# Q/K projection jobs interleaved by head group, with the stacking of Q/K parts and its semaphores split per group

A Trainium2 kernel in raw Bass, reviewed for correctness before it was run.

## The reference

~~~python
import numpy as np
import jax
import jax.numpy as jnp
def _softmax(x, axis=-1):
    return jax.nn.softmax(x, axis=axis)
def _gelu(x):
    return jax.nn.gelu(x, approximate=True)
def _silu(x):
    return jax.nn.silu(x)
def _sigmoid(x):
    return jax.nn.sigmoid(x)
def _layernorm(x, axis=-1, eps=1e-05):
    m = jnp.mean(x, axis=axis, keepdims=True)
    v = jnp.var(x, axis=axis, keepdims=True)
    return (x - m) / jnp.sqrt(v + eps)
def _scatter_add(tgt, idx, src, axis=0):
    return tgt.at[idx].add(src)
def _segment_sum(src, seg, n):
    return jax.ops.segment_sum(src, seg, n)
kernel_name = 'mk_adj_resnorm_d1_adj_r2_406f9f'
def setup_inputs(seed: int=0):
    np.random.seed(seed)
    _w = jnp.asarray
    def _rec_inputs():
        import jax
        import jax.numpy as jnp
        _gk = jax.random.key(seed)
        x = -0.0001538 + 1 * jax.random.normal(jax.random.fold_in(_gk, 1), (32, 256, 384), jnp.float32)
        _a = jax.random.bernoulli(jax.random.fold_in(_gk, 2), 0.0078125, (32, 256, 256))
        _af = _a.astype(jnp.float32)
        _af = _af * jax.random.uniform(jax.random.fold_in(_gk, 3), (32, 256, 256), jnp.float32, 0.05, 0.999992)
        adj = _af
        return (x, adj)
    x, adj = _rec_inputs()
    def _L0_gnn_setup():
        import jax, jax.numpy as jnp
        import numpy as np
        B, N, D, H = (8, 512, 384, 12)
        HD = D // H
        def _split_heads(x):
            b, n, _ = x.shape
            return x.reshape(b, n, H, HD).transpose(0, 2, 1, 3)
        key = jax.random.key(seed)
        ks = jax.random.split(key, 10)
        input_graph = jax.random.normal(ks[0], (B, N, D), dtype=jnp.float32)
        u = jax.random.uniform(ks[1], (B, N, N), dtype=jnp.float32)
        keep = jax.random.uniform(ks[2], (B, N, N)) < 0.15
        adj = jnp.where(keep, u, 0.0)
        s = 1.0 / np.sqrt(D)
        Wq = jax.random.normal(ks[3], (D, D), dtype=jnp.float32) * s
        bq = jnp.zeros((D,), dtype=jnp.float32)
        Wk = jax.random.normal(ks[4], (D, D), dtype=jnp.float32) * s
        bk = jnp.zeros((D,), dtype=jnp.float32)
        Wv = jax.random.normal(ks[5], (D, D), dtype=jnp.float32) * s
        bv = jnp.zeros((D,), dtype=jnp.float32)
        beta = jnp.asarray(0.1, dtype=jnp.float32)
        return {'input_graph': input_graph, 'adj': adj, 'Wq': Wq, 'bq': bq, 'Wk': Wk, 'bk': bk, 'Wv': Wv, 'bv': bv, 'beta': beta}
    _L0_gnn_all = _L0_gnn_setup()
    _L0_gnn_in = {k: v for k, v in _L0_gnn_all.items() if k in ('Wq', 'bq', 'Wk', 'bk', 'Wv', 'bv', 'beta')}
    del _L0_gnn_all
    return {'x': x, 'adj': adj, 'L0_gnn_Wq': _L0_gnn_in['Wq'], 'L0_gnn_bq': _L0_gnn_in['bq'], 'L0_gnn_Wk': _L0_gnn_in['Wk'], 'L0_gnn_bk': _L0_gnn_in['bk'], 'L0_gnn_Wv': _L0_gnn_in['Wv'], 'L0_gnn_bv': _L0_gnn_in['bv'], 'L0_gnn_beta': _L0_gnn_in['beta']}
def reference(x, adj, L0_gnn_Wq, L0_gnn_bq, L0_gnn_Wk, L0_gnn_bk, L0_gnn_Wv, L0_gnn_bv, L0_gnn_beta):
    import jax
    import jax.numpy as jnp
    def _L0_gnn_ref(input_graph, adj, Wq, bq, Wk, bk, Wv, bv, beta):
        import jax, jax.numpy as jnp
        import numpy as np
        B, N, D, H = (8, 512, 384, 12)
        HD = D // H
        def _split_heads(x):
            b, n, _ = x.shape
            return x.reshape(b, n, H, HD).transpose(0, 2, 1, 3)
        q = _split_heads(input_graph @ Wq + bq)
        k = _split_heads(input_graph @ Wk + bk)
        v = _split_heads(input_graph @ Wv + bv)
        scores = jnp.einsum('bhqd,bhkd->bhqk', q, k) / jnp.sqrt(jnp.asarray(HD, input_graph.dtype))
        adj_e = adj[:, None, :, :]
        scores = scores + beta * adj_e
        scores = jnp.where(adj_e > 0, scores, jnp.asarray(-9000000000000000.0, scores.dtype))
        probs = jax.nn.softmax(scores, axis=-1)
        out = jnp.einsum('bhqk,bhkd->bhqd', probs, v)
        return out.transpose(0, 2, 1, 3).reshape(input_graph.shape[0], input_graph.shape[1], D)
    x = _layernorm(x + _L0_gnn_ref(x, adj, L0_gnn_Wq, L0_gnn_bq, L0_gnn_Wk, L0_gnn_bk, L0_gnn_Wv, L0_gnn_bv, L0_gnn_beta), axis=-1)
    return x
_drawn_inputs = setup_inputs
def setup_inputs(seed=0):
    import zlib
    import numpy as np
    out = dict(_drawn_inputs(seed))
    spreads = {'L0_gnn_bq': (0.0, 0.322), 'L0_gnn_bk': (0.0, 0.8), 'L0_gnn_bv': (0.0, 0.1)}
    factors = {}
    for name, (base, spread) in spreads.items():
        noise = np.random.default_rng([zlib.crc32(name.encode()), seed]).standard_normal(out[name].shape)
        drawn = base * np.exp(spread * noise) if base else spread * noise
        out[name] = jnp.asarray(drawn.astype(out[name].dtype))
    for name, factor in factors.items():
        out[name] = (out[name] * factor).astype(out[name].dtype)
    return out
~~~

## The kernel before

This version passed the check below.

~~~python
from contextlib import ExitStack
import concourse.bass as bass
from concourse import mybir
F32 = mybir.dt.float32
F32R = mybir.dt.float32r
I32 = mybir.dt.int32
ALU = mybir.AluOpType
ACT = mybir.ActivationFunctionType
P = 128
PAIRED = ((0, 0), (0, 1), (1, 0))
PARTS = len(PAIRED)
MASKED = -9.0e15
BIG = 3.0e38
EPS = 1e-5
RSQRT_SEED = 0x5F3759DF
NEWTON = 3
DMA = 16
def graph_attention_program(nc, x, adj, wq, bq, wk, bk, wv, bv, beta, out):
    B, N, D = x.shape
    HD = 32
    H = D // HD
    T = N // P
    C = D // P
    G = D // P
    J = P // HD
    STEPS = H
    NS = 3
    AHEAD = NS
    NH = 3
    NT = 2
    NP = 8
    JOB = [(kind, g) for kind in "QK" for g in range(G)] + [("X", 0), ("V", 0), ("X", 1), ("V", 1), ("X", 2)]
    JOBS = len(JOB)
    assert JOBS == 2 * G + T + C
    V_DONE = JOB.index(("V", T - 1))
    LOWS = 2 * G + C
    KV = 2 * G
    EXPS = T * H
    PAIRS = B // 2
    x_v = x.rearrange("b (t p) d -> b p t d", p=P)
    adj_v = adj.rearrange("b (t p) k -> b p t k", p=P)
    out_v = out.rearrange("b (t p) d -> b p t d", p=P)
    ctx = ExitStack()
    with ctx:
        def sb(name, shape, dt=F32):
            return ctx.enter_context(nc.sbuf_tensor(name, shape, dt))
        def sem(name):
            return ctx.enter_context(nc.semaphore(name))
        w_raw = sb("w_raw", [P, 3, C, D])
        w_high = sb("w_high", [P, 3, C, D], F32R)
        w_low = sb("w_low", [P, 3, C, D], F32R)
        qk_bias = sb("qk_bias", [P, 2, G])
        bv_row = sb("bv_row", [P, D])
        beta_col = sb("beta_col", [P, 1])
        ident = sb("ident", [P, P])
        x_sb = sb("x_sb", [P, 2, T, D])
        adj_sb = sb("adj_sb", [P, 2, T, N])
        adj_beta = sb("adj_beta", [P, T, N])
        not_edge = sb("not_edge", [P, T, N])
        bias_sb = sb("bias_sb", [P, 2, T, N])
        x_res = sb("x_res", [P, 2, T, D])
        xt_high = sb("xt_high", [P, 2, C, N], F32R)
        xt_low = sb("xt_low", [P, 2, C, N], F32R)
        qk_parts = sb("qk_parts", [P, 2, 4, G, N], F32R)
        stack = sb("stack", [P, 2, 2, J, G, N], F32R)
        v_sb = sb("v_sb", [P, 2, T, D])
        neg_scores = sb("neg_scores", [P, T * NH, N])
        neg_max = sb("neg_max", [P, 2, T, H])
        probs = sb("probs", [P, T * NH, N])
        row_sum = sb("row_sum", [P, 2, T, H])
        inv_sum = sb("inv_sum", [P, 2, T, H])
        probs_t = sb("probs_t", [P, NP, T, N])
        heads_t = sb("heads_t", [P, N])
        att = sb("att", [P, 2, T, D])
        y_sb = sb("y_sb", [P, T, D])
        stats = sb("stats", [P, T, 6])
        mean_var = sb("mean_var", [P, T, 2])
        var_eps = sb("var_eps", [P, T])
        half_bits = sb("half_bits", [P, T], I32)
        rstd = sb("rstd", [P, T])
        nt_a = sb("nt_a", [P, T])
        nt_b = sb("nt_b", [P, T])
        nt_c = sb("nt_c", [P, T])
        shift = sb("shift", [P, T])
        last_y = sb("last_y", [P, T, D])
        last_stats = sb("last_stats", [P, T, 6])
        last_mean_var = sb("last_mean_var", [P, T, 2])
        last_half = sb("last_half", [P, T], I32)
        last_var, last_rstd, last_a, last_b, last_c, last_shift = (
            sb(f"last_{name}", [P, T]) for name in ("var", "rstd", "a", "b", "c", "shift"))
        o_sb = sb("o_sb", [P, 2, T, D])
        def bank(name):
            return ctx.enter_context(nc.psum_tensor(name, [P, 512], F32))
        s_bank = [bank(f"s_bank{n}") for n in range(NS)]
        t_bank = [bank(f"t_bank{n}") for n in range(NT)]
        o_bank = bank("o_bank")
        j_bank = [bank(f"j_bank{n}") for n in range(2)]
        first_bank = [*j_bank, t_bank[0]]
        assert len(first_bank) == C
        w_in = [sem(f"w_in{n}") for n in range(3)]
        small_in = sem("small_in")
        x_in = [sem(f"x_in{n}") for n in range(2)]
        adj_in = [sem(f"adj_in{n}") for n in range(2)]
        stacked = [sem(f"stacked{j}") for j in range(J)]
        out_done = [sem(f"out_done{n}") for n in range(2)]
        ident_zero = sem("ident_zero")
        ident_ready = sem("ident_ready")
        w_scaled = sem("w_scaled")
        w_high_ready = sem("w_high_ready")
        w_low_ready = sem("w_low_ready")
        scores_ready = sem("scores_ready")
        turned = sem("turned")
        group_ready = sem("group_ready")
        group_turned = sem("group_turned")
        job_ready = sem("job_ready")
        max_ready = sem("max_ready")
        probs_t_v = sem("probs_t_v")
        probs_t_a = sem("probs_t_a")
        low_ready = sem("low_ready")
        high_ready = sem("high_ready")
        exp_ready = sem("exp_ready")
        heads_t_ready = sem("heads_t_ready")
        inv_ready = sem("inv_ready")
        att_ready = sem("att_ready")
        not_edge_ready = sem("not_edge_ready")
        stats_ready = sem("stats_ready")
        moments_ready = sem("moments_ready")
        half_ready = sem("half_ready")
        adj_beta_ready = sem("adj_beta_ready")
        bias_ready = sem("bias_ready")
        res_ready = sem("res_ready")
        y_ready = sem("y_ready")
        var_ready = sem("var_ready")
        chain = sem("chain")
        normed = sem("normed")
        last_chain = sem("last_chain")
        last_normed = sem("last_normed")
        passed_v, passed_p, passed_s = sem("passed_v"), sem("passed_p"), sem("passed_s")
        CHAIN = 4 * NEWTON + 2
        def count(i, par, each, more):
            return i * (2 * each) + (par * each + more)
        def wait(eng, s, value):
            if not (isinstance(value, int) and value <= 0):
                eng.wait_ge(s, value)
        def take_wait(eng, s):
            eng.sem_inc(s, 1)
        def is_last(i, par):
            return isinstance(i, int) and i == PAIRS - 1 and par == 1
        def is_tail(i):
            return isinstance(i, int) and i == PAIRS - 1
        def has_job(i, par, k):
            return JOB[k][0] != "X" or not is_last(i, par)
        def has_low(k):
            return JOB[k][0] != "V"
        def job_count(i, par, k):
            return count(i, par, JOBS, C + (sum(has_job(i, par, n) for n in range(k + 1)) if k >= 0 else k + 1))
        def low_count(i, par, k):
            if k >= 0:
                done = sum(has_job(i, par, n) and has_low(n) for n in range(k + 1))
            else:
                done = -sum(has_low(n) for n in range(JOBS + k + 1, JOBS))
            return count(i, par, LOWS, C + done)
        def jobs_at(i, par, h):
            if h == -1:
                h, i, par = H - 1, i - 1 + par, 1 - par
            if h == H - 1:
                return () if is_tail(i) else ((i + 1, par, 0),)
            k = h + 1
            if k >= JOBS or is_last(i, par) or not has_job(i + par, 1 - par, k):
                return ()
            return ((i + par, 1 - par, k),)
        def walk(eng, batch):
            batch(0, 0)
            batch(0, 1)
            with eng.Fori(1, PAIRS - 1) as i:
                batch(i, 0)
                batch(i, 1)
            batch(PAIRS - 1, 0)
            batch(PAIRS - 1, 1)
        def by_scalar(h):
            return h % 3 == 1
        def copied(n):
            if n < 0:
                v, a = copied(n + H)
                return v - copied(H)[0], a - copied(H)[1]
            a = sum(by_scalar(h) for h in range(n))
            return n - a, a
        def copy_slot_free(eng, i, par, h):
            done = (par * H + h - NP) // J + 1 - par * G
            wait(eng, group_ready, count(i, par, G, done))
        block = ctx.enter_context(nc.Block())
        @block.sync
        def _(sp):
            def load_w(n):
                sp.dma_start(w_raw[:, n, :, :], (wq, wk, wv)[n].rearrange("(c p) n -> p c n", p=P)).then_inc(w_in[n], DMA)
            def held(value):
                return value if isinstance(value, int) else sp.snap(value)
            def load_x(i, par):
                sp.dma_start(x_sb[:, par, :, :], x_v[2 * i + par]).then_inc(x_in[par], DMA)
            def load_adj(i, par):
                sp.dma_start(adj_sb[:, par, :, :], adj_v[2 * i + par]).then_inc(adj_in[par], DMA)
            load_x(0, 0)
            load_w(0)
            with nc.allow_non_contiguous_dma("a few small biases"):
                for n, b in enumerate((bq, bk)):
                    sp.dma_start(qk_bias[:, n, :], b.rearrange("(g p) -> p g", p=P)).then_inc(small_in, DMA)
                sp.dma_start(bv_row[:, :], bv.rearrange("(a d) -> a d", a=1).to_broadcast([P, D])).then_inc(small_in, DMA)
                sp.dma_start(beta_col[:, :], beta.to_broadcast([P, 1])).then_inc(small_in, DMA)
            load_w(1)
            load_x(0, 1)
            load_w(2)
            load_adj(0, 0)
            load_adj(0, 1)
            def stack_parts(i, par):
                multiplied = held(count(i, par, STEPS, -STEPS))
                wait(sp, low_ready, low_count(i, par, KV - 1))
                take_wait(sp, passed_s)
                wait(sp, scores_ready, multiplied)
                for j in range(J):
                    for n, (q_part, k_part) in enumerate(PAIRED):
                        src = qk_parts[HD * j:HD * (j + 1), par, q_part:2 + k_part + 1:2 + k_part - q_part, :, :]
                        sp.dma_start(stack[HD * n:HD * (n + 1), par, :, j, :, :].bitcast(F32),
                                     src.bitcast(F32)).then_inc(stacked[j], DMA)
            def store(i, par):
                wait(sp, normed, count(i, par, T, T))
                sp.dma_start(out_v[2 * i + par], o_sb[:, par, :, :]).then_inc(out_done[par], DMA)
            stack_parts(0, 0)
            def batch(i, par):
                first = isinstance(i, int) and i == 0
                jobs, batches = held(job_count(i, par, -1)), held(count(i, par, 1, 1))
                if not is_tail(i):
                    wait(sp, job_ready, jobs)
                    take_wait(sp, passed_s)
                    wait(sp, res_ready, batches)
                    load_x(i + 1, par)
                    wait(sp, bias_ready, batches)
                    load_adj(i + 1, par)
                if not is_last(i, par):
                    stack_parts(i + par, 1 - par)
                if not first:
                    store(i - 1, par)
            walk(sp, batch)
            store(PAIRS - 1, 0)
            for t in range(T):
                sp.wait_ge(last_normed, t + 1)
                sp.dma_start(out_v[B - 1, :, t, :], o_sb[:, 1, t, :]).then_inc(out_done[1], DMA)
            sp.wait_ge(out_done[0], DMA * PAIRS)
            sp.wait_ge(out_done[1], DMA * (PAIRS - 1 + T))
        @block.tensor
        def _(pe):
            def turn_x(i, par, c, b):
                if c == 0:
                    wait(pe, x_in[par], (i + 1) * DMA)
                for t in range(T):
                    mm = pe.transpose(b[:, t * P:(t + 1) * P], x_sb[:, par, t, c * P:(c + 1) * P], ident[:, :])
                mm.then_inc(job_ready, 1)
            def free_bank(high, low):
                wait(pe, high_ready, high)
                wait(pe, low_ready, low)
            def project(i, par, k, weights_low=0):
                b = j_bank[(C + par * JOBS + k) % 2]
                free_bank(job_count(i, par, k - 2), low_count(i, par, k - 2))
                if k == 0:
                    wait(pe, low_ready, low_count(i, par, -1))
                if k < KV:
                    q, g = k // G, k % G
                    pairs = [(wp[:, q, c, g * P:(g + 1) * P], xp[:, par, c, :])
                             for wp, xp in ((w_high, xt_high), (w_high, xt_low), (w_low, xt_high)) for c in range(C)]
                    n = N
                elif JOB[k][0] == "V":
                    t = JOB[k][1]
                    pairs = [(xp[:, par, c, t * P:(t + 1) * P], wp[:, 2, c, :])
                             for wp, xp in ((w_high, xt_high), (w_high, xt_low), (w_low, xt_high)) for c in range(C)]
                    n = D
                else:
                    turn_x(i + par, 1 - par, JOB[k][1], b)
                    return
                for m, (w, a) in enumerate(pairs):
                    if m == 2 * C:
                        wait(pe, w_low_ready, weights_low)
                    mm = pe.matmul(b[:, 0:n], w, a, start=(m == 0), stop=(m == len(pairs) - 1))
                mm.then_inc(job_ready, 1)
            def scores(i, par, h):
                g, j = h // J, h % J
                if g == 0:
                    wait(pe, stacked[j], count(i, par, PARTS * DMA, PARTS * DMA))
                wait(pe, max_ready, count(i, par, EXPS, T * (h - NS + 1)))
                b = s_bank[h % NS]
                R = PARTS * HD
                for t in range(T):
                    mm = pe.matmul(b[:, t * N:(t + 1) * N], stack[0:R, par, 0, j, g, t * P:(t + 1) * P],
                                   stack[0:R, par, 1, j, g, :], start=True, stop=True)
                mm.then_inc(scores_ready, 1)
            def turn(i, par, h):
                wait(pe, exp_ready, count(i, par, EXPS, T * (h + 1)))
                done_v, done_a = copied(h - NT + 1)
                wait(pe, probs_t_v, count(i, par, copied(H)[0], done_v))
                wait(pe, probs_t_a, count(i, par, copied(H)[1], done_a))
                b = t_bank[h % NT]
                for t in range(T):
                    for k in range(T):
                        mm = pe.transpose(b[:, k * N + t * P:k * N + (t + 1) * P],
                                          probs[:, (T * h + t) % (T * NH), k * P:(k + 1) * P], ident[:, :])
                mm.then_inc(turned, 1)
            def values(i, par, g):
                wait(pe, probs_t_v, count(i, par, copied(H)[0], copied(J * (g + 1))[0]))
                wait(pe, probs_t_a, count(i, par, copied(H)[1], copied(J * (g + 1))[1]))
                if g == 0:
                    wait(pe, high_ready, job_count(i, par, V_DONE))
                wait(pe, att_ready, count(i, par, G, g))
                for k in range(T):
                    for j in range(J):
                        h = J * g + j
                        mm = pe.matmul(o_bank[HD * j:HD * (j + 1), 0:N], v_sb[:, par, k, h * HD:(h + 1) * HD],
                                       probs_t[:, (par * H + h) % NP, k, :], start=(k == 0), stop=(k == T - 1))
                mm.then_inc(group_ready, 1)
            def turn_group(i, par, g):
                wait(pe, heads_t_ready, count(i, par, G, g + 1))
                for t in range(T):
                    mm = pe.transpose(o_bank[:, N + t * P:N + (t + 1) * P], heads_t[:, t * P:(t + 1) * P], ident[:, :])
                mm.then_inc(group_turned, 1)
            pe.wait_ge(ident_ready, 1)
            for c in range(C):
                turn_x(0, 0, c, first_bank[c])
            for k in range(JOBS):
                if k == JOB.index((JOB[k][0], 0)) and JOB[k][0] != "X":
                    pe.wait_ge(w_high_ready, 1 + "QKV".index(JOB[k][0]))
                    project(0, 0, k, 1 + "QKV".index(JOB[k][0]))
                else:
                    project(0, 0, k)
            for h in range(AHEAD):
                scores(0, 0, h)
            project(0, 1, 0)
            def batch(i, par):
                for h in range(H):
                    if h + AHEAD < H:
                        scores(i, par, h + AHEAD)
                    elif not is_last(i, par):
                        scores(i + par, 1 - par, h + AHEAD - H)
                    turn(i, par, h)
                    if h % J == 2:
                        if h > J:
                            values(i, par, h // J - 1)
                        elif not (isinstance(i, int) and i == 0 and par == 0):
                            values(i - 1 + par, 1 - par, G - 1)
                    if h % J == 0 and not (isinstance(i, int) and i == 0 and par == 0 and h <= J):
                        if h > J:
                            turn_group(i, par, h // J - 2)
                        else:
                            turn_group(i - 1 + par, 1 - par, G - 2 + h // J)
                    for job in jobs_at(i, par, h):
                        project(*job)
            walk(pe, batch)
            turn_group(PAIRS - 1, 1, G - 2)
            values(PAIRS - 1, 1, G - 1)
            turn_group(PAIRS - 1, 1, G - 1)
        @block.scalar
        def _(act):
            def exps(i, par, h):
                for t in range(T):
                    wait(act, max_ready, count(i, par, EXPS, T * h + t + 1))
                    if t == 0:
                        wait(act, turned, count(i, par, STEPS, h - NH + 1))
                    slot = (T * h + t) % (T * NH)
                    nc.scalar.activation(probs[:, slot, :], neg_scores[:, slot, :], ACT.Exp,
                                         bias=neg_max[:, par, t, h:h + 1], scale=-1.0,
                                         accum_out=row_sum[:, par, t, h:h + 1]).then_inc(exp_ready, 1)
            def high(i, par, k):
                wait(act, job_ready, job_count(i, par, k))
                b = j_bank[(C + par * JOBS + k) % 2]
                if k < KV:
                    q, g = k // G, k % G
                    if k == 0:
                        for j in range(J):
                            wait(act, stacked[j], count(i, par, PARTS * DMA, -PARTS * DMA))
                    ins = nc.scalar.activation(qk_parts[:, par, 2 * q, g, :], b[:, 0:N], ACT.Identity, bias=qk_bias[:, q, g:g + 1])
                elif JOB[k][0] == "V":
                    t = JOB[k][1]
                    wait(act, group_ready, count(i, par, G, -G))
                    ins = nc.scalar.activation(v_sb[:, par, t, :], b[:, 0:D], ACT.Identity)
                else:
                    ins = nc.scalar.activation(xt_high[:, 1 - par, JOB[k][1], :], b[:, 0:N], ACT.Identity)
                ins.then_inc(high_ready, 1)
            def copy_turned(i, par, h):
                wait(act, turned, count(i, par, STEPS, h + 1))
                copy_slot_free(act, i, par, h)
                nc.scalar.activation(probs_t[:, (par * H + h) % NP, :, :], t_bank[h % NT][:, :].rearrange(
                    "p (k q) -> p k q", k=T), ACT.Identity).then_inc(probs_t_a, 1)
            def copy_group(i, par, g):
                wait(act, group_ready, count(i, par, G, g + 1))
                wait(act, group_turned, count(i, par, G, g))
                nc.scalar.activation(heads_t[:, :], o_bank[:, 0:N], ACT.Identity).then_inc(heads_t_ready, 1)
            for c in range(C):
                act.wait_ge(job_ready, c + 1)
                nc.scalar.activation(xt_high[:, 0, c, :], first_bank[c][:, 0:N], ACT.Identity).then_inc(high_ready, 1)
            for n in range(3):
                if n == 0:
                    act.wait_ge(w_scaled, 2)
                else:
                    act.wait_ge(w_in[n], DMA)
                nc.scalar.activation(w_high[:, n, :, :], w_raw[:, n, :, :], ACT.Identity).then_inc(w_high_ready, 1)
            for k in range(JOBS):
                high(0, 0, k)
            exps(0, 0, 0)
            def batch(i, par):
                start = isinstance(i, int) and i == 0 and par == 0
                for h in range(H):
                    if h + 1 < H:
                        exps(i, par, h + 1)
                    elif not is_last(i, par):
                        exps(i + par, 1 - par, 0)
                    if h >= 1 and by_scalar(h - 1):
                        copy_turned(i, par, h - 1)
                    if h == 0 and by_scalar(H - 1) and not start:
                        copy_turned(i - 1 + par, 1 - par, H - 1)
                    if h % J == 3:
                        if h > J:
                            copy_group(i, par, h // J - 1)
                        elif not start:
                            copy_group(i - 1 + par, 1 - par, G - 1)
                    for job in jobs_at(i, par, h - 1):
                        high(*job)
            walk(act, batch)
            if by_scalar(H - 1):
                copy_turned(PAIRS - 1, 1, H - 1)
            copy_group(PAIRS - 1, 1, G - 1)
        @block.vector
        def _(dve):
            def maxima(i, par, h):
                wait(dve, scores_ready, count(i, par, STEPS, h + 1))
                if h == 0:
                    wait(dve, bias_ready, count(i, par, 1, 1))
                for t in range(T):
                    wait(dve, exp_ready, count(i, par, EXPS, T * (h - NH) + t + 1))
                    take_wait(dve, passed_v)
                    nc.vector.tensor_tensor_reduce(
                        neg_scores[:, (T * h + t) % (T * NH), :], s_bank[h % NS][:, t * N:(t + 1) * N], bias_sb[:, par, t, :],
                        -1.0, BIG, ALU.add, ALU.min, neg_max[:, par, t, h:h + 1]).then_inc(max_ready, 1)
            def low(i, par, k):
                wait(dve, high_ready, job_count(i, par, k))
                b = j_bank[(C + par * JOBS + k) % 2]
                if k < KV:
                    q, g = k // G, k % G
                    ins = nc.vector.scalar_tensor_tensor(qk_parts[:, par, 2 * q + 1, g, :], b[:, 0:N], qk_bias[:, q, g:g + 1],
                                                         qk_parts[:, par, 2 * q, g, :].bitcast(F32), ALU.add, ALU.subtract)
                else:
                    ins = nc.vector.tensor_tensor(xt_low[:, 1 - par, JOB[k][1], :], b[:, 0:N],
                                                  xt_high[:, 1 - par, JOB[k][1], :].bitcast(F32), ALU.subtract)
                ins.then_inc(low_ready, 1)
            def copy_turned(i, par, h):
                wait(dve, turned, count(i, par, STEPS, h + 1))
                copy_slot_free(dve, i, par, h)
                nc.vector.tensor_copy(probs_t[:, (par * H + h) % NP, :, :], t_bank[h % NT][:, :].rearrange(
                    "p (k q) -> p k q", k=T)).then_inc(probs_t_v, 1)
            def invert(i, par, g):
                wait(dve, exp_ready, count(i, par, EXPS, T * J * (g + 1)))
                nc.vector.reciprocal(inv_sum[:, par, :, J * g:J * (g + 1)],
                                     row_sum[:, par, :, J * g:J * (g + 1)]).then_inc(inv_ready, 1)
            def divide(i, par, g):
                wait(dve, group_turned, count(i, par, G, g + 1))
                wait(dve, inv_ready, count(i, par, G, g + 1))
                if g == 0:
                    wait(dve, y_ready, count(i, par, 1, -1))
                nc.vector.tensor_tensor(
                    att[:, par, :, g * P:(g + 1) * P].rearrange("p t (j d) -> p t j d", j=J),
                    o_bank[:, N:2 * N].rearrange("p (t j d) -> p t j d", t=T, j=J),
                    inv_sum[:, par, :, J * g:J * (g + 1)].unsqueeze(3).to_broadcast([P, T, J, HD]),
                    ALU.mult).then_inc(att_ready, 1)
            def edges(i, par):
                wait(dve, adj_in[par], (i + 1) * DMA)
                wait(dve, bias_ready, count(i, par, 1, 0))
                nc.vector.tensor_scalar(not_edge[:, :, :], adj_sb[:, par, :, :], 0.0, MASKED,
                                        ALU.is_le, ALU.mult).then_inc(not_edge_ready, 1)
            def moments(i, par, t):
                if t == 0:
                    wait(dve, y_ready, count(i, par, 1, 1))
                nc.vector.bn_stats(stats[:, t, :], y_sb[:, t, :]).then_inc(stats_ready, 1)
            def gather_moments(i, par):
                wait(dve, normed, count(i, par, T, 0))
                for t in range(T):
                    dve.wait_ge(stats_ready, count(i, par, T, t + 1))
                    take_wait(dve, passed_v)
                    nc.vector.bn_aggr(mean_var[:, t, :], stats[:, t, :]).then_inc(moments_ready, 1)
            def seed(i, par):
                dve.wait_ge(var_ready, count(i, par, 1, 1))
                nc.vector.tensor_scalar(half_bits[:, :], var_eps[:, :].bitcast(I32), 1, None,
                                        ALU.logical_shift_right).then_inc(half_ready, 1)
            def norm_last():
                step = [0]
                def link(ins):
                    step[0] += 1
                    ins.then_inc(last_chain, 1)
                    dve.wait_ge(last_chain, step[0])
                    take_wait(dve, passed_v)
                dve.wait_ge(att_ready, G * B)
                dve.wait_ge(res_ready, B)
                link(nc.vector.tensor_tensor(last_y[:, :, :], att[:, 1, :, :], x_res[:, 1, :, :], ALU.add))
                for t in range(T):
                    ins = nc.vector.bn_stats(last_stats[:, t, :], last_y[:, t, :])
                    if t < T - 1:
                        ins.then_inc(last_chain, 1)
                        step[0] += 1
                link(ins)
                for t in range(T):
                    ins = nc.vector.bn_aggr(last_mean_var[:, t, :], last_stats[:, t, :])
                    if t < T - 1:
                        ins.then_inc(last_chain, 1)
                        step[0] += 1
                link(ins)
                link(nc.vector.tensor_scalar(last_var[:, :], last_mean_var[:, :, 1], 1.0, EPS, ALU.mult, ALU.add))
                link(nc.vector.tensor_scalar(last_half[:, :], last_var[:, :].bitcast(I32), 1, None,
                                             ALU.logical_shift_right))
                link(nc.vector.tensor_scalar(last_rstd[:, :].bitcast(I32), last_half[:, :], -1.0, float(RSQRT_SEED),
                                             ALU.mult, ALU.add))
                for _ in range(NEWTON):
                    link(nc.vector.tensor_tensor(last_a[:, :], last_rstd[:, :], last_rstd[:, :], ALU.mult))
                    link(nc.vector.tensor_tensor(last_b[:, :], last_a[:, :], last_var[:, :], ALU.mult))
                    link(nc.vector.tensor_scalar(last_c[:, :], last_b[:, :], -0.5, 1.5, ALU.mult, ALU.add))
                    link(nc.vector.tensor_tensor(last_rstd[:, :], last_rstd[:, :], last_c[:, :], ALU.mult))
                link(nc.vector.tensor_tensor(last_shift[:, :], last_mean_var[:, :, 0], last_rstd[:, :], ALU.mult))
                dve.wait_ge(out_done[1], DMA * (PAIRS - 1))
                take_wait(dve, passed_v)
                for t in range(T):
                    nc.vector.tensor_scalar(o_sb[:, 1, t, :], last_y[:, t, :], last_rstd[:, t:t + 1],
                                            last_shift[:, t:t + 1], ALU.mult, ALU.subtract).then_inc(last_normed, 1)
            dve.wait_ge(w_in[0], DMA)
            dve.wait_ge(small_in, 4 * DMA)
            scale = float(HD) ** -0.5
            nc.vector.tensor_scalar(w_raw[:, 0, :, :], w_raw[:, 0, :, :], scale, None, ALU.mult).then_inc(w_scaled, 1)
            nc.vector.tensor_scalar(qk_bias[:, 0, :], qk_bias[:, 0, :], scale, None, ALU.mult).then_inc(w_scaled, 1)
            for c in range(C):
                dve.wait_ge(high_ready, c + 1)
                nc.vector.tensor_tensor(xt_low[:, 0, c, :], first_bank[c][:, 0:N], xt_high[:, 0, c, :].bitcast(F32),
                                        ALU.subtract).then_inc(low_ready, 1)
            def weights_low(n):
                dve.wait_ge(w_high_ready, n + 1)
                nc.vector.tensor_tensor(w_low[:, n, :, :], w_raw[:, n, :, :], w_high[:, n, :, :].bitcast(F32),
                                        ALU.subtract).then_inc(w_low_ready, 1)
            weights_low(0)
            weights_low(1)
            for k in range(JOBS):
                if k == G:
                    weights_low(2)
                if k == KV:
                    edges(0, 0)
                if has_low(k):
                    low(0, 0, k)
            for h in range(2):
                maxima(0, 0, h)
            def batch(i, par):
                start = isinstance(i, int) and i == 0 and par == 0
                before, other = i - 1 + par, 1 - par
                for h in range(H):
                    if h + 2 < H:
                        maxima(i, par, h + 2)
                    elif not is_last(i, par):
                        maxima(i + par, other, h + 2 - H)
                    if h == 0 and not start and not by_scalar(H - 1):
                        copy_turned(before, other, H - 1)
                    if h >= 1 and not by_scalar(h - 1):
                        copy_turned(i, par, h - 1)
                    for job in jobs_at(i, par, h - 1):
                        if has_low(job[2]):
                            low(*job)
                    if h == 1 and not is_last(i, par):
                        edges(i + par, other)
                    if h % J == 3:
                        if h > J:
                            invert(i, par, h // J - 1)
                        elif not start:
                            invert(before, other, G - 1)
                    if h == 1 and not start:
                        divide(before, other, G - 2)
                    if h == J + 1 and not start:
                        divide(before, other, G - 1)
                    if h > J + 1 and h % J == 1:
                        divide(i, par, h // J - 2)
                    if h in (J + 3, J + 4) and not start:
                        moments(before, other, h - J - 3)
                    if h == J + 5 and not start:
                        gather_moments(before, other)
                    if h == J + 7 and not start:
                        seed(before, other)
            walk(dve, batch)
            if not by_scalar(H - 1):
                copy_turned(PAIRS - 1, 1, H - 1)
            divide(PAIRS - 1, 1, G - 2)
            invert(PAIRS - 1, 1, G - 1)
            divide(PAIRS - 1, 1, G - 1)
            norm_last()
        @block.gpsimd
        def _(pool):
            nc.gpsimd.memset(ident[:, :], 0.0).then_inc(ident_zero, 1)
            pool.wait_ge(ident_zero, 1)
            nc.gpsimd.affine_select(out=ident[:, :], in_=ident[:, :], compare_op=ALU.not_equal, fill=1.0, base=0,
                                    pattern=[[-1, P]], channel_multiplier=1).then_inc(ident_ready, 1)
            pool.wait_ge(small_in, 4 * DMA)
            def bias(i, par):
                wait(pool, adj_in[par], (i + 1) * DMA)
                wait(pool, bias_ready, count(i, par, 1, 0))
                take_wait(pool, passed_p)
                nc.gpsimd.tensor_scalar(adj_beta[:, :, :], adj_sb[:, par, :, :], 0.0, beta_col[:, 0:1],
                                        ALU.max, ALU.mult).then_inc(adj_beta_ready, 1)
                pool.wait_ge(adj_beta_ready, count(i, par, 1, 1))
                pool.wait_ge(not_edge_ready, count(i, par, 1, 1))
                wait(pool, max_ready, count(i, par, EXPS, -EXPS))
                nc.gpsimd.tensor_tensor(bias_sb[:, par, :, :], adj_beta[:, :, :], not_edge[:, :, :],
                                        ALU.add).then_inc(bias_ready, 1)
            def residual(i, par):
                wait(pool, x_in[par], (i + 1) * DMA)
                wait(pool, y_ready, count(i, par, 1, -1))
                nc.gpsimd.tensor_tensor(x_res[:, par, :, :], x_sb[:, par, :, :],
                                        bv_row[:, :].unsqueeze(1).to_broadcast([P, T, D]), ALU.add).then_inc(res_ready, 1)
            def add_residual(i, par):
                wait(pool, att_ready, count(i, par, G, G))
                pool.wait_ge(res_ready, count(i, par, 1, 1))
                wait(pool, normed, count(i, par, T, 0))
                nc.gpsimd.tensor_tensor(y_sb[:, :, :], att[:, par, :, :], x_res[:, par, :, :], ALU.add).then_inc(y_ready, 1)
            def layer_norm(i, par):
                step = [0]
                def link(ins):
                    step[0] += 1
                    ins.then_inc(chain, 1)
                    pool.wait_ge(chain, count(i, par, CHAIN, step[0]))
                    take_wait(pool, passed_p)
                wait(pool, moments_ready, count(i, par, T, T))
                take_wait(pool, passed_p)
                nc.gpsimd.tensor_scalar(var_eps[:, :], mean_var[:, :, 1], 1.0, EPS, ALU.mult, ALU.add).then_inc(var_ready, 1)
                pool.wait_ge(var_ready, count(i, par, 1, 1))
                pool.wait_ge(half_ready, count(i, par, 1, 1))
                take_wait(pool, passed_p)
                link(nc.gpsimd.tensor_scalar(rstd[:, :].bitcast(I32), half_bits[:, :], -1.0, float(RSQRT_SEED),
                                             ALU.mult, ALU.add))
                for _ in range(NEWTON):
                    link(nc.gpsimd.tensor_tensor(nt_a[:, :], rstd[:, :], rstd[:, :], ALU.mult))
                    link(nc.gpsimd.tensor_tensor(nt_b[:, :], nt_a[:, :], var_eps[:, :], ALU.mult))
                    link(nc.gpsimd.tensor_scalar(nt_c[:, :], nt_b[:, :], -0.5, 1.5, ALU.mult, ALU.add))
                    link(nc.gpsimd.tensor_tensor(rstd[:, :], rstd[:, :], nt_c[:, :], ALU.mult))
                link(nc.gpsimd.tensor_tensor(shift[:, :], mean_var[:, :, 0], rstd[:, :], ALU.mult))
                assert step[0] == CHAIN
                wait(pool, out_done[par], i * DMA)
                take_wait(pool, passed_p)
                for t in range(T):
                    nc.gpsimd.tensor_scalar(o_sb[:, par, t, :], y_sb[:, t, :], rstd[:, t:t + 1], shift[:, t:t + 1],
                                            ALU.mult, ALU.subtract).then_inc(normed, 1)
            bias(0, 0)
            residual(0, 0)
            def batch(i, par):
                start = isinstance(i, int) and i == 0 and par == 0
                if not is_last(i, par):
                    bias(i + par, 1 - par)
                if not start:
                    add_residual(i - 1 + par, 1 - par)
                if not is_last(i, par):
                    residual(i + par, 1 - par)
                if not start:
                    layer_norm(i - 1 + par, 1 - par)
            walk(pool, batch)
_INS = ["x", "adj", "L0_gnn_Wq", "L0_gnn_bq", "L0_gnn_Wk", "L0_gnn_bk", "L0_gnn_Wv", "L0_gnn_bv", "L0_gnn_beta"]
def kernel(**inputs):
    import numpy as _np
    import concourse.bacc as _bacc
    from concourse import mybir as _mybir
    from concourse.bass_utils import run_bass_kernel_spmd as _run
    nc = _bacc.Bacc("TRN2", target_bir_lowering=False, num_devices=1)
    arrays, args = {}, []
    for name in _INS:
        a = _np.ascontiguousarray(inputs[name])
        if a.ndim == 0 or name.endswith("beta"):
            a = a.reshape(1, 1)
        arrays[f"in_{name}_dram"] = a
        args.append(nc.dram_tensor(f"in_{name}_dram", a.shape, _mybir.dt.from_np(a.dtype), kind="ExternalInput").ap())
    shape = inputs["x"].shape
    args.append(nc.dram_tensor("out_0_dram", shape, _mybir.dt.float32, kind="ExternalOutput").ap())
    graph_attention_program(nc, *args)
    r = _run(nc, [arrays], core_ids=[0])
    return r.results[0]["out_0_dram"]
~~~

## The change

The projection jobs are reordered so that Q and K of one head group come next to each other. The copies that stack their high and low parts for the score matmul can then start as soon as one group is ready, rather than after all six projections. Stacking is issued per group, each (group, head-in-group) pair has its own semaphore, and every head's score matmul waits only for its own three copies. The next batch's first heads should therefore be ready earlier.

~~~diff
--- before.py
+++ after.py
@@ -28,9 +28,9 @@
     AHEAD = NS
     NH = 3
     NT = 2
     NP = 8
-    JOB = [(kind, g) for kind in "QK" for g in range(G)] + [("X", 0), ("V", 0), ("X", 1), ("V", 1), ("X", 2)]
+    JOB = [(kind, g) for g in range(G) for kind in "QK"] + [("X", 0), ("V", 0), ("X", 1), ("V", 1), ("X", 2)]
     JOBS = len(JOB)
     assert JOBS == 2 * G + T + C
     V_DONE = JOB.index(("V", T - 1))
     LOWS = 2 * G + C
@@ -100,9 +100,9 @@
         w_in = [sem(f"w_in{n}") for n in range(3)]
         small_in = sem("small_in")
         x_in = [sem(f"x_in{n}") for n in range(2)]
         adj_in = [sem(f"adj_in{n}") for n in range(2)]
-        stacked = [sem(f"stacked{j}") for j in range(J)]
+        stacked = [[sem(f"stacked{g}_{j}") for j in range(J)] for g in range(G)]
         out_done = [sem(f"out_done{n}") for n in range(2)]
         ident_zero = sem("ident_zero")
         ident_ready = sem("ident_ready")
         w_scaled = sem("w_scaled")
@@ -210,34 +210,38 @@
             load_x(0, 1)
             load_w(2)
             load_adj(0, 0)
             load_adj(0, 1)
-            def stack_parts(i, par):
-                multiplied = held(count(i, par, STEPS, -STEPS))
-                wait(sp, low_ready, low_count(i, par, KV - 1))
+            def stack_group(i, par, g):
+                if g == 0:
+                    wait(sp, scores_ready, held(count(i, par, STEPS, -STEPS)))
+                wait(sp, low_ready, low_count(i, par, 2 * g + 1))
                 take_wait(sp, passed_s)
-                wait(sp, scores_ready, multiplied)
                 for j in range(J):
                     for n, (q_part, k_part) in enumerate(PAIRED):
-                        src = qk_parts[HD * j:HD * (j + 1), par, q_part:2 + k_part + 1:2 + k_part - q_part, :, :]
-                        sp.dma_start(stack[HD * n:HD * (n + 1), par, :, j, :, :].bitcast(F32),
-                                     src.bitcast(F32)).then_inc(stacked[j], DMA)
+                        src = qk_parts[HD * j:HD * (j + 1), par, q_part:2 + k_part + 1:2 + k_part - q_part, g, :]
+                        sp.dma_start(stack[HD * n:HD * (n + 1), par, :, j, g, :].bitcast(F32),
+                                     src.bitcast(F32)).then_inc(stacked[g][j], DMA)
             def store(i, par):
                 wait(sp, normed, count(i, par, T, T))
                 sp.dma_start(out_v[2 * i + par], o_sb[:, par, :, :]).then_inc(out_done[par], DMA)
-            stack_parts(0, 0)
+            for g in range(G):
+                stack_group(0, 0, g)
             def batch(i, par):
                 first = isinstance(i, int) and i == 0
                 jobs, batches = held(job_count(i, par, -1)), held(count(i, par, 1, 1))
+                if not is_last(i, par):
+                    stack_group(i + par, 1 - par, 0)
                 if not is_tail(i):
                     wait(sp, job_ready, jobs)
                     take_wait(sp, passed_s)
                     wait(sp, res_ready, batches)
                     load_x(i + 1, par)
                     wait(sp, bias_ready, batches)
                     load_adj(i + 1, par)
                 if not is_last(i, par):
-                    stack_parts(i + par, 1 - par)
+                    stack_group(i + par, 1 - par, 1)
+                    stack_group(i + par, 1 - par, 2)
                 if not first:
                     store(i - 1, par)
             walk(sp, batch)
             store(PAIRS - 1, 0)
@@ -262,9 +266,9 @@
                 free_bank(job_count(i, par, k - 2), low_count(i, par, k - 2))
                 if k == 0:
                     wait(pe, low_ready, low_count(i, par, -1))
                 if k < KV:
-                    q, g = k // G, k % G
+                    g, q = k // 2, k % 2
                     pairs = [(wp[:, q, c, g * P:(g + 1) * P], xp[:, par, c, :])
                              for wp, xp in ((w_high, xt_high), (w_high, xt_low), (w_low, xt_high)) for c in range(C)]
                     n = N
                 elif JOB[k][0] == "V":
@@ -281,10 +285,9 @@
                     mm = pe.matmul(b[:, 0:n], w, a, start=(m == 0), stop=(m == len(pairs) - 1))
                 mm.then_inc(job_ready, 1)
             def scores(i, par, h):
                 g, j = h // J, h % J
-                if g == 0:
-                    wait(pe, stacked[j], count(i, par, PARTS * DMA, PARTS * DMA))
+                wait(pe, stacked[g][j], count(i, par, PARTS * DMA, PARTS * DMA))
                 wait(pe, max_ready, count(i, par, EXPS, T * (h - NS + 1)))
                 b = s_bank[h % NS]
                 R = PARTS * HD
                 for t in range(T):
@@ -368,12 +371,12 @@
             def high(i, par, k):
                 wait(act, job_ready, job_count(i, par, k))
                 b = j_bank[(C + par * JOBS + k) % 2]
                 if k < KV:
-                    q, g = k // G, k % G
-                    if k == 0:
+                    g, q = k // 2, k % 2
+                    if q == 0:
                         for j in range(J):
-                            wait(act, stacked[j], count(i, par, PARTS * DMA, -PARTS * DMA))
+                            wait(act, stacked[g][j], count(i, par, PARTS * DMA, -PARTS * DMA))
                     ins = nc.scalar.activation(qk_parts[:, par, 2 * q, g, :], b[:, 0:N], ACT.Identity, bias=qk_bias[:, q, g:g + 1])
                 elif JOB[k][0] == "V":
                     t = JOB[k][1]
                     wait(act, group_ready, count(i, par, G, -G))
@@ -439,9 +442,9 @@
             def low(i, par, k):
                 wait(dve, high_ready, job_count(i, par, k))
                 b = j_bank[(C + par * JOBS + k) % 2]
                 if k < KV:
-                    q, g = k // G, k % G
+                    g, q = k // 2, k % 2
                     ins = nc.vector.scalar_tensor_tensor(qk_parts[:, par, 2 * q + 1, g, :], b[:, 0:N], qk_bias[:, q, g:g + 1],
                                                          qk_parts[:, par, 2 * q, g, :].bitcast(F32), ALU.add, ALU.subtract)
                 else:
                     ins = nc.vector.tensor_tensor(xt_low[:, 1 - par, JOB[k][1], :], b[:, 0:N],
~~~

## The check

The check is the build for the chip, then a run in the instruction-level simulator with its race detector on. The run must end, and the outputs must be finite and agree with the reference within bounds. The ways it can end:

A. it passes
B. a data race: two accesses to the same memory (SBUF, PSUM or DRAM) that nothing orders, a PSUM bank conflict among them
C. a semaphore race: a wait that different increments can meet, or an increment or clear that is not ordered with a wait and can change what the wait sees
D. deadlock or hang: instructions wait on each other for ever, whether the build finds the cycle, the simulator stops, or the run times out
E. NaN or inf turns up in an output or on the way
F. wrong values: finite, but they differ from the reference by more than the check allows
G. a read of memory that was never written or still holds another tile's data, or an access out of bounds
H. the build refuses the kernel: no space, an operand or instruction that the hardware rules do not allow, or a check of the builder such as low-precision accumulation
I. the chip stops the program with an error

## The review, before the run

Numbers: T=2, G=3, J=4, H=12, JOBS=11, KV=6, LOWS=9, AHEAD=3. Batch n = 2i+par.

**Job order and indices (safe).** JOB is now Q0 K0 Q1 K1 Q2 K2 X0 V0 X1 V1 X2. `g, q = k // 2, k % 2` is used in `project`, `high` and `low` alike. `V_DONE` is still 9 and the X/V tail is unchanged, so the bank parity and `free_bank` counts hold. In the prologue, k=0 waits for weight 1 and k=1 for weight 2. The vector engine makes `weights_low(0)` and `weights_low(1)` before any `low`, and weight 2 at k=3, before V0.

**Shapes (safe).** Source and destination are both [32, 2, 256]. The step slices still pick parts {0,2}, {0,3} and {1,2}.

**qk_parts reuse (safe if the semaphore value means what it says).** `high` waits at q==0 for `stacked[g][j]` at 48n-48, which is every copy of batch n-2 from this half. K and both `low` writes follow through program order and `high_ready`. The copies wait for `low_count(i, par, 2 * g + 1)`, so Q_g and K_g are complete in both parts.

**stack reuse (safe).** `scores_ready` ≥ 12(n-1) is waited at g==0 and covers groups 1 and 2 by SP program order. `stack` is doubled by `par`.

**Deadlock (none found).** SP now waits for `low(n+1, 1)` before `load_x(i + 1, par)`. That `low` comes at h=1 of batch n, and the first transpose needing the loaded x is at h=5. Groups 1 and 2 follow at h=3 and h=5, and neither has a path back to SP.

**`stacked[g][j]` across batches (least trusted).** Each batch adds 3×16=48 to each of these semaphores, and the PE waits for 48(n+1). This is sound only if no copy of batch n+1 can increment before all three copies of batch n have landed. Otherwise 32 from batch n plus 16 from batch n+1 also makes 48.

- Before the change, SP waited for job 5 of batch n+1. The PE issues that job at h=4 of batch n. By then `scores(n, 0..3)` had waited on all four `stacked[j]`, so the previous 48 were proven complete.
- Now `stack_group(n+1, g)` waits for job 2g+1, which the PE issues at h=2g, after `scores(n, 2g+3)`.
  - g=0: heads 0..3 have been waited for, so all of `stacked[0][*]` is covered.
  - g=1: job 3 comes after head 5. Only `stacked[1][0]` and `stacked[1][1]` are covered. Heads 6 and 7 wait at h=3 and h=4, after the job that releases the new copies.
  - g=2: job 5 comes after head 7. Heads 8..11 wait at h=5..8, so none of `stacked[2][*]` is covered.

Other possible orderings:
- `scores_ready` ≥ 12n proves only batch n-1.
- The scalar engine's wait in `high(n+1, 2g)` is for 48n, again only batch n-1.
- The vector engine reaches `low(n+1, 5)` after `maxima(n, 7)`, which is still short of head 8.
- `res_ready`, `bias_ready` and `job_ready` on SP concern earlier batches.
- Issue from the same SP queue does not help. The Trainium skill's page on DMA says completion is not FIFO per issuing engine, and that two transfers in flight on one semaphore can meet a wait early.

This already happens between batches 0 and 1. `stack_group(0, 1, 2)` may add to `stacked[2][3]` while `scores(0, 0, 11)` still has its wait for 48 ahead of it.

Simulated values would probably be right, since batch 0's copies are much older, so F is unlikely. A detector that checks ordering should object to the wait itself. The main way to pass is a detector that treats copies from one queue as completing in order.

**Other limits.** Eight more semaphores stay below the 256 on the core, of which some are reserved. Two waits before one `take_wait` already occur in `layer_norm`. Numerics are unchanged.

Chances: A 18%, B 7%, C 68%, D 3%, E 0.5%, F 1%, G 0.5%, H 1.5%, I 0.5%.

Forecast: C

## The result

The version failed with a semaphore race.

~~~text
SemaphoreRace: SP (I-133) increments semaphore 114:stacked1_2 from 48 to 64 and is not ordered after PE (I-643)'s wait for it >= 48, which can be met by SP (I-85) (incremented it to 16), SP (I-86) (incremented it to 32), SP (I-87) (incremented it to 48) and also by SP (I-86) (incremented it to 32), SP (I-87) (incremented it to 48) and this update: on hardware the wait may pass after either.
~~~

## The repair

A later version passed the same check. Against the failing version:

~~~diff
--- before.py
+++ after.py
@@ -101,7 +101,7 @@
         small_in = sem("small_in")
         x_in = [sem(f"x_in{n}") for n in range(2)]
         adj_in = [sem(f"adj_in{n}") for n in range(2)]
-        stacked = [[sem(f"stacked{g}_{j}") for j in range(J)] for g in range(G)]
+        stacked = [[[sem(f"stacked{par}_{g}_{j}") for j in range(J)] for g in range(G)] for par in range(2)]
         out_done = [sem(f"out_done{n}") for n in range(2)]
         ident_zero = sem("ident_zero")
         ident_ready = sem("ident_ready")
@@ -220,7 +220,7 @@
                     for n, (q_part, k_part) in enumerate(PAIRED):
                         src = qk_parts[HD * j:HD * (j + 1), par, q_part:2 + k_part + 1:2 + k_part - q_part, g, :]
                         sp.dma_start(stack[HD * n:HD * (n + 1), par, :, j, g, :].bitcast(F32),
-                                     src.bitcast(F32)).then_inc(stacked[g][j], DMA)
+                                     src.bitcast(F32)).then_inc(stacked[par][g][j], DMA)
             def store(i, par):
                 wait(sp, normed, count(i, par, T, T))
                 sp.dma_start(out_v[2 * i + par], o_sb[:, par, :, :]).then_inc(out_done[par], DMA)
@@ -286,7 +286,7 @@
                 mm.then_inc(job_ready, 1)
             def scores(i, par, h):
                 g, j = h // J, h % J
-                wait(pe, stacked[g][j], count(i, par, PARTS * DMA, PARTS * DMA))
+                wait(pe, stacked[par][g][j], (i + 1) * (PARTS * DMA))
                 wait(pe, max_ready, count(i, par, EXPS, T * (h - NS + 1)))
                 b = s_bank[h % NS]
                 R = PARTS * HD
@@ -375,7 +375,7 @@
                     g, q = k // 2, k % 2
                     if q == 0:
                         for j in range(J):
-                            wait(act, stacked[g][j], count(i, par, PARTS * DMA, -PARTS * DMA))
+                            wait(act, stacked[par][g][j], i * (PARTS * DMA))
                     ins = nc.scalar.activation(qk_parts[:, par, 2 * q, g, :], b[:, 0:N], ACT.Identity, bias=qk_bias[:, q, g:g + 1])
                 elif JOB[k][0] == "V":
                     t = JOB[k][1]
~~~

## Which parts matter

Each of these was run through the same check:

- the repair without its part at lines 378 to 378 (from `wait(act, stacked[g][j], count(i, par, PARTS * DMA, -PARTS * DMA))`) of the failing version: was refused by the build ("IndexError: list index out of range /   line 678, in kernel: graph_attention_program(nc, *args) /   line 360, in graph_attention_program: @block.scalar")

## Why

**The fault.** Each `stacked[g][j]` serves every batch, three copies of 16 at a time. For batch n = 2i+par, the PE waits in `scores` with `wait(pe, stacked[g][j], count(i, par, PARTS * DMA, PARTS * DMA))`, that is 48(n+1). That wait identifies batch n's copies only if batch n+1's copies to the same semaphore cannot begin before batch n's three have landed, and this wait is the first to ask for 48(n+1).

The change removed that order. `stack_group` for batch n+1 is released by `wait(sp, low_ready, low_count(i, par, 2 * g + 1))`. During batch n the PE issues job 2g+1 of batch n+1 at h = 2g, after `scores` for head 2g+3.

- Group 0: heads 0 to 3 have already waited.
- Group 1: job 3 is issued at h = 2, after head 5. Heads 6 and 7 wait at h = 3 and h = 4.
- Group 2: job 5 is issued at h = 4, after head 7. Heads 8 to 11 wait later still.

The other guard, `wait(sp, scores_ready, held(count(i, par, STEPS, -STEPS)))`, equals 12n when batch n+1 is stacked. It proves batches up to n-1 only.

**The message.** `stacked1_2` is group 1, j = 2, which is head 6, the first uncovered wait in the list above. Three copies take it to 16, 32 and 48 (I-85, I-86, I-87), so these are batch 0's. The step from 48 to 64 (I-133) is the fourth copy, the first of batch 1. Nothing orders it after the PE's wait for 48. I-86, I-87 and I-133 also sum to 48 while I-85 is unfinished, which is the second set the tool lists.

The earlier version waited for `low_count(i, par, KV - 1)`, job 5, before any copy. By then heads 0 to 3 had waited on all four `stacked[j]`, so batch n's 48 was proven complete.

**The repair.** The semaphore list gains a `par` index, and the copies increment `stacked[par][g][j]`. The PE waits for `(i + 1) * (PARTS * DMA)`. The next increments on one semaphore now come from batch n+2. Before those, SP waits at g == 0 for `scores_ready` ≥ 12(n+1), so every head of batch n has been multiplied and its wait has passed. SP's program order extends this to groups 1 and 2. This is a cure, because batch n+2's copies cannot be counted before batch n's waits have passed.

The scalar engine's wait becomes `i * (PARTS * DMA)`, the same demand (batch n-2's copies done) on the parity's own counter. The next increments on it are batch n's own copies, which follow `low`, and `low` follows this `high`.

The four edited places form one unit. The run without the scalar line was refused with an IndexError. `stacked[g]` is then a list of three groups, so `stacked[0][3]` is out of range at g = 0, j = 3. That shows the index must follow the new shape. It says nothing about whether the scalar wait would also have raced.

**Not settled.** The tool named one pair. Whether it would also have reported the group 2 semaphores or the scalar wait is not run. Moving the release of groups 1 and 2 after their heads' waits should also order them, at the cost of overlap; not run.

## On a chip

It could do harm. The Trainium skill's page on DMA says that copies from one issuing engine need not complete in order, and that two in flight on one semaphore can let a wait pass early. The score matmul could then read `stack` rows that have not landed; how likely this kernel's timing makes that is not shown, since the older copies are issued well ahead.

## The review in hindsight

The review named the cause and chose the right letter. The deciding step was setting the release point of each group against the PE's program order: "job 3 comes after head 5. Only `stacked[1][0]` and `stacked[1][1]` are covered. Heads 6 and 7 wait at h=3 and h=4". The tool's `stacked1_2` is head 6, the first of those.

It also worked the sum the tool prints, 32 from one batch plus 16 from the next. It closed the escapes one by one: `scores_ready`, the scalar wait, the vector engine's progress and the order of the SP queue. The comparison with the old release at job 5 explained why the same counting scheme had passed before.

Its worked example between batches 0 and 1 used `stacked[2][3]`, while the report came on group 1. Its own table covers that semaphore, so this is no error.

## What to carry to other kernels

When copies are released earlier, or one semaphore is split into several, recheck for each semaphore that its next round of increments cannot start before a wait has proven the previous round complete. Several copies that add to one semaphore make a count ambiguous when two rounds can overlap: part of the old round plus part of the new gives the same number, and the Trainium skill's page on DMA says queue order does not prevent it. A separate semaphore for each of the two buffers was the cure here; with such a split, check that the guard on the buffer's reuse orders the next round after a wait that proves the old round complete.
